# A change to a kernel

A Trainium2 kernel in raw Bass. Each change is traced through the code before it is run; then its result is given, and at the end why.

## The inputs

From the reference program:

~~~python
kernel_name = 'mk_macaron_d1_jaxref_r8_1b28fb'
~~~

The reference program's inputs, by name, type and shape:

~~~text
L0_attn_x: float32 [4, 512, 128]
L0_attn_in_proj_w: float32 [772, 128]
L0_attn_conv_w: float32 [512, 4]
L0_attn_conv_b: float32 [512]
L0_attn_dt_bias: float32 [4]
L0_attn_A_log: float32 [4]
L0_attn_D: float32 [4]
L0_attn_norm_w: float32 [256]
L0_attn_out_proj_w: float32 [128, 256]
L0_attn_ln_w: float32 [128]
L0_attn_ln_b: float32 [128]
L0_ffn_Wr: float32 [128, 8]
L0_ffn_br: float32 [8]
L0_ffn_W1: float32 [8, 128, 512]
L0_ffn_b1: float32 [8, 512]
L0_ffn_W2: float32 [8, 512, 128]
L0_ffn_b2: float32 [8, 128]
~~~

## The kernel

This version passes the check below. Parts that the changes do not touch are left out, as marked.

~~~python
import concourse.bass as bass
from concourse import mybir
from contextlib import ExitStack
F32 = mybir.dt.float32
BF16 = mybir.dt.bfloat16
I32 = mybir.dt.int32
U32 = mybir.dt.uint32
ALU = mybir.AluOpType
ACT = mybir.ActivationFunctionType
AX = mybir.AxisListType
ds = bass.ds
P = 128
BATCH, SEQ, D = 4, 512, 128
TOK = BATCH * SEQ
NT = TOK // P
NC = SEQ // P
NE, HID, KTOP = 8, 512, 2
HC = HID // P
NG = KTOP * NT
SLOT_TILES = NG + NE - 1
TRIO = 3
TURNS = SLOT_TILES // TRIO
assert SLOT_TILES % TRIO == 0
W1W = HID + HC
INNER, STATE, HEADS, HD, TAPS = 256, 128, 4, 64, 4
CONV = INNER + 2 * STATE
IC = INNER // P
VECS = NE * HC + CONV // P + IC
EPS = 1e-5
LEAST_DECAY = -100.0
RSQRT_SEED = float(0x5F3759DF)
Z0, DT0, X0 = 0, INNER, INNER + HEADS
WCOLS = 2 * INNER + 2 * STATE + HEADS
class Steps:
    def __init__(self, engine, sem):
        self.engine, self.sem, self.base, self.n, self.fixed = engine, sem, 0, 0, 0
    def done(self, instruction):
        instruction.then_inc(self.sem, 1)
        self.n += 1
    def settle(self):
        self.engine.wait_ge(self.sem, self.base + self.n)
    def link(self, instruction):
        self.done(instruction)
        self.settle()
    def enter(self, i, per):
        self.fixed = self.base + self.n
        self.base, self.n, self.per = self.fixed + i * per, 0, per
    def leave(self, count):
        assert self.n == self.per, (self.n, self.per)
        self.base, self.n = self.fixed + count * self.per, 0
BLOCKS = (2, 3, 0, 1, 4, 5)
def early(turn):
    return isinstance(turn, int) and turn == 0
def in_steps(engine, ahead):
    def step(turn, u):
        for k in sorted(ahead, reverse=True):
            t, w = turn + (u + k) // TRIO, (u + k) % TRIO
            if not (isinstance(t, int) and t >= TURNS):
                ahead[k](t, w)
    for j in range(max(ahead)):
        for k in sorted(ahead, reverse=True):
            if j < k:
                ahead[k](0, j)
    for u in range(TRIO):
        step(0, u)
    with engine.Fori(1, TURNS - 1) as turn:
        for u in range(TRIO):
            step(turn, u)
    for u in range(TRIO):
        step(TURNS - 1, u)
def row(tensor, t):
    return tensor[:, ds(t, 1), :].rearrange("p a c -> p (a c)")
def macaron_block(nc, x, in_proj_w, conv_w, conv_b, dt_bias, A_log, D_skip, norm_w, out_proj_w,
                  ln_w, ln_b, Wr, br, W1, b1, W2, b2, out):
    ctx = ExitStack()
    with ctx:
        def sb(name, shape, dt=F32):
            return ctx.enter_context(nc.sbuf_tensor(name, shape, dt))
        def sem(name):
            return ctx.enter_context(nc.semaphore(name))
        X = sb("X", [P, NT, D])
        XN = sb("XN", [P, NT, D])
        XNT = sb("XNT", [P, TOK])
# ... lines 84 to 91 left out
        WT = sb("WT", [P, WCOLS])
# ... lines 93 to 104 left out
        ident = sb("ident", [P, P])
        ones = sb("ones", [P, P])
        upto = sb("upto", [P, P])
        after = sb("after", [P, P])
# ... lines 109 to 160 left out
        XG = [sb(f"XG{u}", [P, D]) for u in range(TRIO)]
        XT = [sb(f"XT{u}", [P, P]) for u in range(TRIO)]
        W1B = [sb(f"W1B{u}", [P, W1W]) for u in range(TRIO)]
        H = [sb(f"H{u}", [P, HC, P]) for u in range(TRIO)]
        YS = [sb(f"YS{u}", [P, D]) for u in range(TRIO)]
# ... lines 166 to 168 left out
        sp = [sb(f"sp{k}", [P, NT, HEADS]) for k in range(5)]
        dt = sb("dt", [P, NT, HEADS])
        la = sb("la", [P, NT, HEADS])
        decay = sb("decay", [P, 3, NT, HEADS])
# ... lines 173 to 179 left out
        gm = [sb(f"gm{u}", [P, P]) for u in range(2)]
        seg_rhs = [sb(f"seg_rhs{u}", [P, HEADS, P]) for u in range(2)]
        eseg = [sb(f"eseg{u}", [P, HEADS, P]) for u in range(2)]
        mix = [sb(f"mix{u}", [P, HEADS, P]) for u in range(2)]
        S = sb("S", [P, INNER])
        yi = sb("yi", [P, INNER])
        yt = [sb(f"yt{u}", [P, INNER]) for u in range(2)]
        y2T = sb("y2T", [P, NC, IC, P])
        sq = [sb(f"sq{u}", [P, IC, P]) for u in range(2)]
        O = sb("O", [P, NT, D + 1])
        res, fin = Y1, Y2
        PS = [ctx.enter_context(nc.psum_tensor(f"PS{i}", [P, 512], F32)) for i in range(8)]
        xn_dram = nc.dram_tensor("xn_rows", [TOK, D], F32, kind="Internal").ap()
        y_dram = nc.dram_tensor("y_rows", [KTOP * TOK + SLOT_TILES * P, D], F32, kind="Internal").ap()
# ... lines 194 to 207 left out
        s_xnt = sem("s_xnt")
# ... lines 209 to 233 left out
        s_sp = sem("s_sp")
        s_spe = sem("s_spe")
        s_la = sem("s_la")
        s_dec = sem("s_dec")
        s_dece = sem("s_dece")
# ... lines 239 to 244 left out
        s_trb = sem("s_trb")
        s_seg = sem("s_seg")
        s_bt = sem("s_bt")
        s_es = sem("s_es")
        s_xd = sem("s_xd")
        s_xe = sem("s_xe")
        s_gmm = sem("s_gmm")
        s_mix = sem("s_mix")
# ... lines 253 to 260 left out
        s_oc = sem("s_oc")
# ... lines 262 to 265 left out
        N_CONST = 11
        N_PARAMS = 12 + 2 * IC
        WR, PARAMS, WEIGHTS = 16 * 2, 16 * N_PARAMS, 16 * 3
# ... lines 269 to 313 left out
        def _(pool):
# ... lines 315 to 339 left out
            def experts(layer):
                pool.wait_ge(s_xnd, 16 * BATCH * (layer + 1))
                pool.wait_ge(s_rows, layer + 1)
                def gather(j):
                    u = j % TRIO
                    if j >= TRIO:
                        pool.wait_ge(s_xt, layer * SLOT_TILES + j - TRIO + 1)
                    g.indirect_dma_start(out=XG[u][:], out_offset=None, in_=xn_dram,
                                         in_offset=bass.IndirectOffsetOnAxis(ap=rows_in[:, j:j + 1], axis=0)
                                         ).then_inc(s_gath[u], 16)
                def scatter(j):
                    u = j % TRIO
                    pool.wait_ge(s_yc, layer * SLOT_TILES + j + 1)
                    g.indirect_dma_start(out=y_dram, in_=YS[u][:], in_offset=None,
                                         out_offset=bass.IndirectOffsetOnAxis(ap=rows_out[:, j:j + 1], axis=0)
                                         ).then_inc(s_sc[u], 16)
                ahead = TRIO + 2
                for j in range(ahead):
                    gather(j)
                for j in range(SLOT_TILES):
                    if j + ahead < SLOT_TILES:
                        gather(j + ahead)
                    scatter(j)
            def mixer():
                def segments(q, u):
                    if not (isinstance(q, int) and q < 2):
                        pool.wait_ge(s_seg, q - 1)
                    g.tensor_tensor(seg_rhs[u][:], upto[:].unsqueeze(1).broadcast_to([P, HEADS, P]),
                                    row(la, q).unsqueeze(2).broadcast_to([P, HEADS, P]), ALU.mult).then_inc(s_segr, 1)
                def mixing(q, u):
                    pool.wait_ge(s_gmm, q + 1)
                    pool.wait_ge(s_es, q + 1)
                    if not (isinstance(q, int) and q < 2):
                        pool.wait_ge(s_yp, q - 1)
                    g.tensor_tensor(mix[u][:], eseg[u][:], gm[u][:].unsqueeze(1).broadcast_to([P, HEADS, P]),
                                    ALU.mult).then_inc(s_mix, 1)
                pool.wait_ge(s_la, 1)
                segments(0, 0)
                segments(1, 1)
                pool.wait_ge(s_par, PARAMS)
                for k in range(BATCH):
                    xb = X[:, k * NC:(k + 1) * NC, :]
                    g.tensor_tensor(xb, xb, lnb[:].unsqueeze(1).broadcast_to([P, NC, D]), ALU.add).then_inc(s_lnb, 1)
                for u in range(2):
                    segments(2 + u, u)
                    mixing(u, u)
                with pool.Fori(1, NT // 2 - 1) as turn:
                    for u in range(2):
                        segments(2 * turn + 2 + u, u)
                        mixing(2 * turn + u, u)
                for u in range(2):
                    mixing(NT - 2 + u, u)
# ... lines 392 to 394 left out
        @block.tensor
        def _(pe):
            mm = nc.tensor.matmul
            def norm_project(n, rhs, width):
                def small(g):
                    pe.wait_ge(s_xnt, BATCH * n + g + 1)
                    for t in range(g * NC, (g + 1) * NC):
                        last = mm(PS[2][:, t * width:(t + 1) * width], XNT[:, t * P:(t + 1) * P], rhs,
                                  start=True, stop=True)
                    return last
                for g in range(BATCH):
                    pe.wait_ge(s_xn, NT * n + (g + 1) * NC)
                    if g >= 2:
                        pe.wait_ge(s_xnt, BATCH * n + g - 1)
                    for c in range(NC):
                        last = nc.tensor.transpose(PS[g % 2][:, c * P:(c + 1) * P], XN[:, g * NC + c, :], ident[:])
                    last.then_inc(s_lnT, 1)
                    if g:
                        small(g - 1)
                small(BATCH - 1).then_inc(s_small, 1)
            def weights():
                pe.wait_ge(s_par, PARAMS)
                for c in range(4):
                    nc.tensor.transpose(PS[6][:, c * P:(c + 1) * P], in_rows[:, c, :], ident[:])
                for c in range(2):
                    nc.tensor.transpose(PS[7][:, c * P:(c + 1) * P], in_rows[:, 4 + c, :], ident[:])
                nc.tensor.transpose(PS[7][:, 256:256 + HEADS], in_rows_dt[:], ident[0:HEADS, 0:HEADS])
                nc.tensor.transpose(PS[7][:, 260:260 + VECS], vec_rows[:], ident[0:VECS, 0:VECS])
                for c in range(IC):
                    last = nc.tensor.transpose(PS[5][:, c * P:(c + 1) * P], out_rows[:, c * P:(c + 1) * P], ident[:])
                last.then_inc(s_prep, 1)
            def experts(layer):
# ... lines 427 to 455 left out
                def down(turn, u):
# ... lines 457 to 462 left out
                    for c in range(HC):
                        last = mm(PS[1][:, 0:D], H[u][:, c, :], W2S[:, ds(e, 1), c, :].rearrange("p a d -> p (a d)"),
                                  start=(c == 0), stop=(c == HC - 1))
                    last.then_inc(s_y, 1)
                in_steps(pe, {2: turned, 1: up, 0: down})
            def mixer():
                pe.wait_ge(s_la, 1)
                flat = la[:].rearrange("p t h -> p (t h)")
                for k, m in enumerate((upto, after, ones)):
                    last = mm(PS[3][:, k * NT * HEADS:(k + 1) * NT * HEADS], m[:], flat, start=True, stop=True)
                last.then_inc(s_dec, 1)
                pe.wait_ge(s_dece, 1)
                def project(n, m):
                    k = BLOCKS[m]
                    if m >= 2:
                        pe.wait_ge(s_cv, n * TAPS + (m - 1))
                    elif n is not 0:
                        pe.wait_ge(s_silu, n * 6 - 1 + m)
                    w0 = X0 + k * P if k < TAPS else Z0 + (k - TAPS) * P
                    mm(PS[m % 2][:], WT[:, w0:w0 + P], XNT[:, ds(n * SEQ, SEQ)], start=True,
                       stop=True).then_inc(s_proj, 1)
                def segments(q, u):
                    pe.wait_ge(s_segr, q + 1)
                    if q is not 0:
                        pe.wait_ge(s_es, q)
                    mm(PS[5][:], after[:], seg_rhs[u][:].rearrange("p h t -> p (h t)"), start=True,
                       stop=True).then_inc(s_seg, 1)
                def batch(b, last_batch=False):
                    first = isinstance(b, int) and b == 0
                    def s1(c):
                        q = b * NC + c
                        tile = slice(c * P, (c + 1) * P)
                        if c == 0:
                            pe.wait_ge(s_silu, b * 6 + TAPS)
                        if not (first and c == 0):
                            pe.wait_ge(s_gmm, q)
                        for i in range(IC):
                            nc.tensor.transpose(PS[2][:, i * P:(i + 1) * P], conv[i][:, tile], ident[:])
                        mm(PS[2][:, 2 * P:3 * P], conv[2][:, tile], conv[3][:, tile], start=True,
                           stop=True).then_inc(s_tr, 1)
                        if c < NC - 1:
                            if not (first and c == 0):
                                pe.wait_ge(s_bt, b * (NC - 1) + c)
                            if not first and c == 0:
                                pe.wait_ge(s_oc, q - 1)
                            nc.tensor.transpose(PS[4][:, 2 * P:3 * P], conv[2][:, tile], ident[:]).then_inc(s_trb, 1)
                    def s2(c):
                        q = b * NC + c
                        tile = slice(c * P, (c + 1) * P)
                        u = c % 2
                        if not (first and c == 0):
                            pe.wait_ge(s_yt, q)
                        for i in range(IC):
                            mm(PS[6][:, i * P:(i + 1) * P], conv[i][:, tile], diagD[:, i, :], start=(i == 0),
                               stop=False, skip_group_check=True)
                        pe.wait_ge(s_mix, q + 1)
                        pe.wait_ge(s_xd, q + 1)
                        for h in range(HEADS):
                            last = mm(PS[6][:, h * HD:(h + 1) * HD], mix[u][:, h, :], xdt[u][:, h * HD:(h + 1) * HD],
                                      start=False, stop=True, skip_group_check=True)
                        if c:
                            pe.wait_ge(s_S, b * (NC - 1) + c)
                            last = mm(PS[6][:, INNER:2 * INNER], conv[3][:, tile], S[:], start=True, stop=True,
                                      skip_group_check=True)
                        last.then_inc(s_yp, 1)
                        if c < NC - 1:
                            pe.wait_ge(s_bt, b * (NC - 1) + c + 1)
                            pe.wait_ge(s_xe, b * (NC - 1) + c + 1)
                            if not (first and c == 0):
                                pe.wait_ge(s_S, b * (NC - 1) + c)
                            mm(PS[3][:, 0:INNER], btok[u][:], xend[u][:], start=True, stop=True).then_inc(s_u, 1)
                    def s3(c):
                        q = b * NC + c
                        pe.wait_ge(s_yt, q + 1)
                        if not (first and c == 0):
                            pe.wait_ge(s_y2, q)
                        for i in range(IC):
                            last = nc.tensor.transpose(PS[7][:, i * P:(i + 1) * P], yt[c % 2][:, i * P:(i + 1) * P], ident[:])
                        last.then_inc(s_yT, 1)
                    s1(0)
                    for c in range(NC):
                        if c + 1 < NC:
                            s1(c + 1)
                        if not last_batch:
                            if c == 0:
                                project(b + 1, 0)
                            project(b + 1, c + 1)
                        s2(c)
                        if not (last_batch and c >= NC - 2):
                            segments(b * NC + c + 2, c % 2)
                        if c:
                            s3(c - 1)
                        if c == 1:
                            if not first:
                                pe.wait_ge(s_bt, (b + 1) * (NC - 1))
                                project_out(b * NC - 1, NC - 1)
                        elif c:
                            if c == 2:
                                pe.wait_ge(s_bt, (b + 1) * (NC - 1))
                            project_out(b * NC + c - 2, c - 2)
                    if not last_batch:
                        project(b + 1, TAPS + 1)
                    s3(NC - 1)
                    project_out(b * NC + NC - 2, NC - 2)
                def project_out(q, c):
                    pe.wait_ge(s_y2, q + 1)
                    if q is not 0:
                        pe.wait_ge(s_oc, q)
                    for i in range(IC):
                        mm(PS[4][:, 0:D], y2T[:, c, i, :], WoT[:, i, :], start=(i == 0), stop=(i == IC - 1))
                    pe.wait_ge(s_sq, q + 1)
                    for i in range(IC):
                        last = mm(PS[4][:, D:D + 1], sq[c % 2][:, i, :], ones[:, 0:1], start=(i == 0), stop=(i == IC - 1))
                    last.then_inc(s_o, 1)
                segments(0, 0)
                segments(1, 1)
                for m in range(TAPS + 2):
                    project(0, m)
                batch(0)
                with pe.Fori(1, BATCH - 1) as b:
                    batch(b)
                batch(BATCH - 1, True)
                project_out(NT - 1, NC - 1)
            pe.wait_ge(s_const, N_CONST)
            pe.wait_ge(s_wr, WR)
            norm_project(0, WrS[:], NE)
            weights()
            experts(0)
            norm_project(1, WT[:, DT0:DT0 + HEADS], HEADS)
            mixer()
            norm_project(2, WrS[:], NE)
            experts(1)
        @block.scalar
        def _(act):
            A = nc.scalar.activation
            st = Steps(act, s_act)
            def norm_project(n):
                for g in range(BATCH):
                    act.wait_ge(s_lnT, BATCH * n + g + 1)
                    A(XNT[:, g * SEQ:(g + 1) * SEQ], PS[g % 2][:], ACT.Copy).then_inc(s_xnt, 1)
            def weights():
                act.wait_ge(s_prep, 1)
                act.wait_ge(s_par, PARAMS)
                st.done(A(WT[:, Z0:Z0 + INNER], PS[6][:, 0:INNER], ACT.Copy))
                st.done(A(WT[:, X0:X0 + INNER], PS[6][:, INNER:2 * INNER], ACT.Copy))
                st.done(A(WT[:, X0 + INNER:X0 + CONV], PS[7][:, 0:2 * P], ACT.Copy))
                st.done(A(WT[:, DT0:DT0 + HEADS], PS[7][:, 256:256 + HEADS], ACT.Copy))
                st.done(A(W1S[:, :, HID:W1W], PS[7][:, 260:260 + NE * HC].rearrange("p (e c) -> p e c", e=NE), ACT.Copy))
                st.done(A(cb[:], PS[7][:, 260 + NE * HC:260 + NE * HC + TAPS], ACT.Copy))
                st.done(A(nw[:], PS[7][:, 260 + NE * HC + TAPS:260 + VECS], ACT.Copy))
                st.done(A(expA[:], alog[:], ACT.Exp))
                st.settle()
                st.done(A(WoT[:, 0, :], PS[5][:, 0:P], ACT.Copy, scale=nw[:, 0:1]))
                st.settle()
                A(WoT[:, 1, :], PS[5][:, P:2 * P], ACT.Copy, scale=nw[:, 1:2]).then_inc(s_w1s, 1)
            def experts(layer):
                act.wait_ge(s_gd, layer + 1)
                A(ge[:], gd[:], ACT.Exp).then_inc(s_ge, 1)
                act.wait_ge(s_te, layer + 1)
                act.wait_ge(s_w1s, 1)
                B0 = layer * SLOT_TILES
                act.wait_ge(s_w, WEIGHTS)
                def weights_of(turn, u):
                    j = turn * TRIO + u
                    e = act.value_load(te_i[0:1, ds(j, 1)], min_val=0, max_val=NE - 1)
                    if not early(turn):
                        act.wait_ge(s_upb, B0 + j - TRIO + 1)
                        act.wait_ge(s_ra, B0 + j - TRIO + 1)
                        act.wait_ge(s_rb, B0 + j - TRIO + 1)
                    A(W1B[u][:], W1S[:, ds(e, 1), :].rearrange("p a h -> p (a h)"), ACT.Copy).then_inc(s_w1, 1)
                def relu(turn, u):
                    j = turn * TRIO + u
                    act.wait_ge(s_upb, B0 + j + 1)
                    act.wait_ge(s_w1, B0 + j + 1)
                    if not early(turn):
                        act.wait_ge(s_y, B0 + j - TRIO + 1)
                    for c in range(2):
                        last = A(H[u][:, 2 + c, :], PS[2 + TRIO + u][:, c * P:(c + 1) * P], ACT.Relu,
                                 bias=W1B[u][:, HID + 2 + c:HID + 3 + c])
                    last.then_inc(s_rb, 1)
                in_steps(act, {2: weights_of, 1: relu})
            def mixer():
                act.wait_ge(s_sp, 1)
                A(sp[1][:], sp[0][:], ACT.Exp, scale=-1.0).then_inc(s_spe, 1)
                act.wait_ge(s_dec, 1)
                A(decay[:].rearrange("p k t h -> p (k t h)"), PS[3][:, 0:3 * NT * HEADS], ACT.Exp).then_inc(s_dece, 1)
                def tap(n, m):
                    k = BLOCKS[m]
                    act.wait_ge(s_proj, n * 6 + (m + 1))
                    if n is not 0:
                        act.wait_ge(s_silu, n * 6 - 6 + (m + 1))
                    A(acc[m][:], PS[m % 2][:], ACT.Identity, bias=cb[:, k:k + 1],
                      scale=cw[:, k, TAPS - 1:TAPS]).then_inc(s_tap, 1)
                def silu(n, m):
                    if m < TAPS:
                        act.wait_ge(s_cv, n * TAPS + (m + 1))
                        if n is not 0:
                            act.wait_ge(s_yp, n * NC)
                        A(conv[BLOCKS[m]][:], acc[m][:], ACT.Silu).then_inc(s_silu, 1)
                    else:
                        act.wait_ge(s_proj, n * 6 + (m + 1))
                        if n is not 0:
                            act.wait_ge(s_y2, n * NC)
                        A(gz[:, m - TAPS, :], PS[m % 2][:], ACT.Silu).then_inc(s_silu, 1)
                def decays(q, u):
                    act.wait_ge(s_seg, q + 1)
                    if not (isinstance(q, int) and q < 2):
                        act.wait_ge(s_mix, q - 1)
                    A(eseg[u][:].rearrange("p h t -> p (h t)"), PS[5][:], ACT.Exp).then_inc(s_es, 1)
                def copy_out(q):
                    act.wait_ge(s_o, q + 1)
                    A(row(O, q), PS[4][:, 0:D + 1], ACT.Copy).then_inc(s_oc, 1)
                def batch(b, last_batch=False):
                    first = isinstance(b, int) and b == 0
                    def copy_b(c):
                        act.wait_ge(s_trb, b * (NC - 1) + (c + 1))
                        if c >= 2:
                            act.wait_ge(s_u, b * (NC - 1) + (c - 1))
                        elif not first:
                            act.wait_ge(s_u, b * (NC - 1))
                        A(btok[c % 2][:], PS[4][:, 2 * P:3 * P], ACT.Copy).then_inc(s_bt, 1)
                    def squares(c):
                        q = b * NC + c
                        act.wait_ge(s_y2, q + 1)
                        if not (first and c < 2):
                            act.wait_ge(s_o, q - 1)
                        A(sq[c % 2][:], y2T[:, c, :, :], ACT.Square).then_inc(s_sq, 1)
                    copy_b(0)
                    for c in range(NC):
                        if c + 1 < NC - 1:
                            copy_b(c + 1)
                        if not last_batch:
                            tap(b + 1, c)
                        if not (last_batch and c >= NC - 2):
                            decays(b * NC + c + 2, c % 2)
                        if c:
                            squares(c - 1)
                        if not (first and c == 1) and c:
                            copy_out(b * NC + c - 2)
                    if not last_batch:
                        for m in range(TAPS):
                            silu(b + 1, m)
                    squares(NC - 1)
                    copy_out(b * NC + NC - 2)
                    if not last_batch:
                        for m in (TAPS, TAPS + 1):
                            silu(b + 1, m)
                decays(0, 0)
                decays(1, 1)
                for m in range(TAPS):
                    tap(0, m)
                for m in range(TAPS + 2):
                    silu(0, m)
                batch(0)
                with act.Fori(1, BATCH - 1) as b:
                    batch(b)
                batch(BATCH - 1, True)
                copy_out(NT - 1)
            norm_project(0)
            weights()
            experts(0)
            norm_project(1)
            mixer()
            norm_project(2)
            experts(1)
        @block.vector
        def _(dve):
            v = nc.vector
            st = Steps(dve, s_dve)
            def rsqrt(r, val, tmp):
                st.link(v.tensor_scalar(r.bitcast(I32), val.bitcast(I32), -0.5, RSQRT_SEED, ALU.mult, ALU.add))
                for _ in range(3):
                    st.link(v.tensor_tensor(tmp, r, r, ALU.mult))
                    st.link(v.scalar_tensor_tensor(out=tmp, in0=tmp, scalar=-0.5, in1=val, op0=ALU.mult, op1=ALU.mult))
                    st.link(v.scalar_tensor_tensor(out=r, in0=tmp, scalar=1.5, in1=r, op0=ALU.add, op1=ALU.mult))
# ... lines 738 to 753 left out
            def parameters():
                dve.wait_ge(s_par, PARAMS)
                dve.wait_ge(s_w1s, 1)
                for c in range(IC):
                    st.done(v.tensor_scalar(diagD[:, c, :], ident[:], Dch[:, c:c + 1], None, ALU.mult))
                st.settle()
# ... lines 760 to 830 left out
            def experts(layer):
                B0 = layer * SLOT_TILES
                dve.wait_ge(s_te, layer + 1)
                dve.wait_ge(s_w, WEIGHTS)
                def copy_xt(turn, u):
                    j = turn * TRIO + u
                    dve.wait_ge(s_xt, B0 + j + 1)
                    if not early(turn):
                        dve.wait_ge(s_upb, B0 + j - TRIO + 1)
                    v.tensor_copy(XT[u][:], PS[0][:, 0:P]).then_inc(s_xtc, 1)
                def relu(turn, u):
                    j = turn * TRIO + u
                    dve.wait_ge(s_upa, B0 + j + 1)
                    dve.wait_ge(s_w1, B0 + j + 1)
                    for c in range(2):
                        last = v.tensor_scalar(H[u][:, c, :], PS[2 + u][:, c * P:(c + 1) * P],
                                               W1B[u][:, HID + c:HID + c + 1], 0.0, ALU.add, ALU.max)
                    last.then_inc(s_ra, 1)
                def add_bias(turn, u):
                    j = turn * TRIO + u
                    e = dve.value_load(te_i[0:1, ds(j, 1)], min_val=0, max_val=NE - 1)
                    dve.wait_ge(s_y, B0 + j + 1)
                    if not early(turn):
                        dve.wait_ge(s_sc[u], 16 * (layer * TURNS + turn))
                    v.tensor_tensor(YS[u][:], PS[1][:, 0:D], row(B2S, e), ALU.add).then_inc(s_yc, 1)
                in_steps(dve, {2: copy_xt, 1: relu, 0: add_bias})
                for g in range(BATCH):
                    dve.wait_ge(s_yl[g], 32 * (layer + 1))
                    for t in range(g * NC, (g + 1) * NC):
                        st.done(v.scalar_tensor_tensor(out=X[:, t, :], in0=Y1[:, t, :], scalar=gate[:, 0, t:t + 1],
                                                       in1=X[:, t, :], op0=ALU.mult, op1=ALU.add))
                    st.settle()
                    for t in range(g * NC, (g + 1) * NC):
                        last = v.scalar_tensor_tensor(out=X[:, t, :], in0=Y2[:, t, :], scalar=gate[:, 1, t:t + 1],
                                                      in1=X[:, t, :], op0=ALU.mult, op1=ALU.add)
                    last.then_inc(s_comb, 1)
                dve.wait_ge(s_comb, BATCH * (layer + 1))
            def time_steps():
                dve.wait_ge(s_small, 2)
                st.link(v.tensor_tensor(dtr[:], PS[2][:, 0:NT * HEADS].rearrange("p (t h) -> p t h", h=HEADS),
                                        dtb[:].unsqueeze(1).broadcast_to([P, NT, HEADS]), ALU.add))
                v.scalar_tensor_tensor(out=sp[0][:], in0=dtr[:], scalar=-1.0, in1=dtr[:], op0=ALU.mult,
                                       op1=ALU.max).then_inc(s_sp, 1)
                dve.wait_ge(s_spe, 1)
                e, z, z2, p = sp[1][:], sp[2][:], sp[3][:], sp[4][:]
                st.link(v.tensor_scalar(z2, e, 2.0, None, ALU.add))
                st.link(v.reciprocal(z, z2))
                st.link(v.tensor_tensor(z, z, e, ALU.mult))
                st.link(v.tensor_tensor(z2, z, z, ALU.mult))
                st.link(v.tensor_scalar(p, z2, 1.0 / 17, None, ALU.mult))
                for k in (15, 13, 11, 9, 7, 5, 3):
                    st.link(v.scalar_tensor_tensor(out=p, in0=p, scalar=1.0 / k, in1=z2, op0=ALU.add, op1=ALU.mult))
                st.link(v.scalar_tensor_tensor(out=p, in0=p, scalar=1.0, in1=z, op0=ALU.add, op1=ALU.mult))
                st.link(v.tensor_scalar(z, dtr[:], 0.0, None, ALU.max))
                st.link(v.scalar_tensor_tensor(out=dt[:], in0=p, scalar=2.0, in1=z, op0=ALU.mult, op1=ALU.add))
                dve.wait_ge(s_w1s, 1)
                st.link(v.tensor_tensor(la[:], dt[:], expA[:].unsqueeze(1).broadcast_to([P, NT, HEADS]), ALU.mult))
                v.tensor_scalar(la[:], la[:], -1.0, LEAST_DECAY, ALU.mult, ALU.max).then_inc(s_la, 1)
                dve.wait_ge(s_dece, 1)
                st.link(v.tensor_tensor(dtd[:], dt[:], decay[:, 1, :, :], ALU.mult))
            def mixer():
                time_steps()
                def by_head(tensor, q):
                    return row(tensor, q).unsqueeze(2).broadcast_to([P, HEADS, HD])
                def heads(ap):
                    return ap.rearrange("p (h d) -> p h d", h=HEADS)
                def taps(n, m):
                    k = BLOCKS[m]
                    dve.wait_ge(s_tap, n * TAPS + (m + 1))
                    for j in range(TAPS - 1):
                        back = TAPS - 1 - j
                        last = v.scalar_tensor_tensor(out=acc[m][:, back:SEQ], in0=PS[m % 2][:, 0:SEQ - back],
                                                      scalar=cw[:, k, j:j + 1], in1=acc[m][:, back:SEQ],
                                                      op0=ALU.mult, op1=ALU.add)
                        if j < TAPS - 2:
                            st.link(last)
                    last.then_inc(s_cv, 1)
                def by_chunk(k, q):
                    return (decay[:, k, ds(q, 1), :].rearrange("p a h -> p (a h)").unsqueeze(2)
                            .broadcast_to([P, HEADS, HD]))
                def batch(b, last_batch=False):
                    first = isinstance(b, int) and b == 0
                    def d1(c):
                        q = b * NC + c
                        u = c % 2
                        dve.wait_ge(s_tr, q + 1)
                        if not (first and c < 2):
                            dve.wait_ge(s_yp, q - 1)
                        v.tensor_tensor(heads(xdt[u][:]), heads(PS[2][:, 0:INNER]), by_head(dt, q),
                                        ALU.mult).then_inc(s_xd, 1)
                        if c < NC - 1:
                            if c >= 2:
                                dve.wait_ge(s_u, b * (NC - 1) + (c - 1))
                            elif not first:
                                dve.wait_ge(s_u, b * (NC - 1))
                            v.tensor_tensor(heads(xend[u][:]), heads(PS[2][:, 0:INNER]), by_head(dtd, q),
                                            ALU.mult).then_inc(s_xe, 1)
                        if not (first and c < 2):
                            dve.wait_ge(s_mix, q - 1)
                        v.tensor_tensor(gm[u][:], PS[2][:, INNER:INNER + P], upto[:], ALU.mult).then_inc(s_gmm, 1)
                    def d2(c):
                        q = b * NC + c
                        u = c % 2
                        dve.wait_ge(s_yp, q + 1)
                        if c < NC - 1:
                            dve.wait_ge(s_u, b * (NC - 1) + (c + 1))
                            if c:
                                st.link(v.tensor_tensor(heads(S[:]), heads(S[:]), by_chunk(2, q), ALU.mult))
                                v.tensor_tensor(S[:], S[:], PS[3][:, 0:INNER], ALU.add).then_inc(s_S, 1)
                            else:
                                v.tensor_copy(S[:], PS[3][:, 0:INNER]).then_inc(s_S, 1)
                            dve.wait_ge(s_S, b * (NC - 1) + (c + 1))
                        if not (first and c < 2):
                            dve.wait_ge(s_yT, q - 1)
                        if c:
                            st.link(v.tensor_tensor(heads(yi[:]), heads(PS[6][:, INNER:2 * INNER]), by_chunk(0, q),
                                                    ALU.mult))
                            v.tensor_tensor(yt[u][:], yi[:], PS[6][:, 0:INNER], ALU.add).then_inc(s_yt, 1)
                        else:
                            v.tensor_copy(yt[u][:], PS[6][:, 0:INNER]).then_inc(s_yt, 1)
                    def d3(c):
                        q = b * NC + c
                        dve.wait_ge(s_yT, q + 1)
                        if c == 0:
                            dve.wait_ge(s_silu, (b + 1) * 6)
                        if not first:
                            dve.wait_ge(s_o, q - NC + 1)
                        v.tensor_tensor(y2T[:, c, :, :], PS[7][:, 0:INNER].rearrange("p (i t) -> p i t", i=IC),
                                        gz[:, :, c * P:(c + 1) * P], ALU.mult).then_inc(s_y2, 1)
                    d1(0)
                    for c in range(NC):
                        if c + 1 < NC:
                            d1(c + 1)
                        if not last_batch:
                            taps(b + 1, c)
                        d2(c)
                        if c:
                            d3(c - 1)
                    d3(NC - 1)
                for m in range(TAPS):
                    taps(0, m)
                before = st.n
                batch(0)
                steps = st.n - before
# ... lines 975 to 978 left out
                batch(BATCH - 1, True)
                dve.wait_ge(s_oc, NT)
                st.link(v.tensor_scalar(rv[:], O[:, :, D], 1.0 / INNER, EPS, ALU.mult, ALU.add))
                rsqrt(rs[:], rv[:], rt[:])
# ... lines 983 to 1018 left out
_INS = ["L0_attn_x", "L0_attn_in_proj_w", "L0_attn_conv_w", "L0_attn_conv_b", "L0_attn_dt_bias", "L0_attn_A_log",
        "L0_attn_D", "L0_attn_norm_w", "L0_attn_out_proj_w", "L0_attn_ln_w", "L0_attn_ln_b", "L0_ffn_Wr", "L0_ffn_br",
        "L0_ffn_W1", "L0_ffn_b1", "L0_ffn_W2", "L0_ffn_b2"]
def kernel(**inputs):
# ... lines 1023 to 1028 left out
    for name in _INS:
        a = _np.ascontiguousarray(inputs[name])
        arrays[f"in_{name}"] = a
        args.append(nc.dram_tensor(f"in_{name}", a.shape, _mybir.dt.from_np(a.dtype), kind="ExternalInput").ap())
    out = nc.dram_tensor("out_x", (BATCH, SEQ, D), F32, kind="ExternalOutput").ap()
# ... lines 1034 to 1037 left out
~~~

## The check

Each version is built for the chip and then run in the instruction-level simulator with its race detector on. The run must end, and the outputs must be finite and agree with the reference within bounds. A version can fail by a data race, a semaphore race, a deadlock, NaN or inf, wrong values, a read of memory that it has not written, or a refusal by the build. The simulator fills memory that was never written with NaN and refuses most reads of bytes that still belong to an earlier tile.

## Change 1, to the kernel above

~~~diff
--- before.py
+++ after.py
@@ -51,6 +51,8 @@
 BLOCKS = (2, 3, 0, 1, 4, 5)
 def early(turn):
     return isinstance(turn, int) and turn == 0
+def beyond(i, n):
+    return not (isinstance(i, int) and i < n)
 def in_steps(engine, ahead):
     def step(turn, u):
         for k in sorted(ahead, reverse=True):
@@ -181,6 +183,7 @@
         seg_rhs = [sb(f"seg_rhs{u}", [P, HEADS, P]) for u in range(2)]
         eseg = [sb(f"eseg{u}", [P, HEADS, P]) for u in range(2)]
         mix = [sb(f"mix{u}", [P, HEADS, P]) for u in range(2)]
+        spare = sb("spare", [P, 1])
         S = sb("S", [P, INNER])
         yi = sb("yi", [P, INNER])
         yt = [sb(f"yt{u}", [P, INNER]) for u in range(2)]
@@ -362,14 +365,14 @@
                     scatter(j)
             def mixer():
                 def segments(q, u):
-                    if not (isinstance(q, int) and q < 2):
+                    if beyond(q, 2):
                         pool.wait_ge(s_seg, q - 1)
                     g.tensor_tensor(seg_rhs[u][:], upto[:].unsqueeze(1).broadcast_to([P, HEADS, P]),
                                     row(la, q).unsqueeze(2).broadcast_to([P, HEADS, P]), ALU.mult).then_inc(s_segr, 1)
                 def mixing(q, u):
                     pool.wait_ge(s_gmm, q + 1)
                     pool.wait_ge(s_es, q + 1)
-                    if not (isinstance(q, int) and q < 2):
+                    if beyond(q, 2):
                         pool.wait_ge(s_yp, q - 1)
                     g.tensor_tensor(mix[u][:], eseg[u][:], gm[u][:].unsqueeze(1).broadcast_to([P, HEADS, P]),
                                     ALU.mult).then_inc(s_mix, 1)
@@ -395,7 +398,7 @@
         @block.tensor
         def _(pe):
             mm = nc.tensor.matmul
-            def norm_project(n, rhs, width):
+            def norm_project(n, rhs, width, besides=None):
                 def small(g):
                     pe.wait_ge(s_xnt, BATCH * n + g + 1)
                     for t in range(g * NC, (g + 1) * NC):
@@ -404,13 +407,13 @@
                     return last
                 for g in range(BATCH):
                     pe.wait_ge(s_xn, NT * n + (g + 1) * NC)
-                    if g >= 2:
-                        pe.wait_ge(s_xnt, BATCH * n + g - 1)
                     for c in range(NC):
-                        last = nc.tensor.transpose(PS[g % 2][:, c * P:(c + 1) * P], XN[:, g * NC + c, :], ident[:])
+                        last = nc.tensor.transpose(PS[3 + g][:, c * P:(c + 1) * P], XN[:, g * NC + c, :], ident[:])
                     last.then_inc(s_lnT, 1)
                     if g:
                         small(g - 1)
+                        if besides:
+                            besides(g)
                 small(BATCH - 1).then_inc(s_small, 1)
             def weights():
                 pe.wait_ge(s_par, PARAMS)
@@ -466,24 +469,18 @@
                     last.then_inc(s_y, 1)
                 in_steps(pe, {2: turned, 1: up, 0: down})
             def mixer():
-                pe.wait_ge(s_la, 1)
-                flat = la[:].rearrange("p t h -> p (t h)")
-                for k, m in enumerate((upto, after, ones)):
-                    last = mm(PS[3][:, k * NT * HEADS:(k + 1) * NT * HEADS], m[:], flat, start=True, stop=True)
-                last.then_inc(s_dec, 1)
-                pe.wait_ge(s_dece, 1)
                 def project(n, m):
                     k = BLOCKS[m]
                     if m >= 2:
                         pe.wait_ge(s_cv, n * TAPS + (m - 1))
-                    elif n is not 0:
+                    elif beyond(n, 1):
                         pe.wait_ge(s_silu, n * 6 - 1 + m)
                     w0 = X0 + k * P if k < TAPS else Z0 + (k - TAPS) * P
                     mm(PS[m % 2][:], WT[:, w0:w0 + P], XNT[:, ds(n * SEQ, SEQ)], start=True,
                        stop=True).then_inc(s_proj, 1)
                 def segments(q, u):
                     pe.wait_ge(s_segr, q + 1)
-                    if q is not 0:
+                    if beyond(q, 1):
                         pe.wait_ge(s_es, q)
                     mm(PS[5][:], after[:], seg_rhs[u][:].rearrange("p h t -> p (h t)"), start=True,
                        stop=True).then_inc(s_seg, 1)
@@ -494,8 +491,10 @@
                         tile = slice(c * P, (c + 1) * P)
                         if c == 0:
                             pe.wait_ge(s_silu, b * 6 + TAPS)
-                        if not (first and c == 0):
-                            pe.wait_ge(s_gmm, q)
+                        if c:
+                            pe.wait_ge(s_xe, b * (NC - 1) + c)
+                        elif not first:
+                            pe.wait_ge(s_xd, q)
                         for i in range(IC):
                             nc.tensor.transpose(PS[2][:, i * P:(i + 1) * P], conv[i][:, tile], ident[:])
                         mm(PS[2][:, 2 * P:3 * P], conv[2][:, tile], conv[3][:, tile], start=True,
@@ -504,7 +503,9 @@
                             if not (first and c == 0):
                                 pe.wait_ge(s_bt, b * (NC - 1) + c)
                             if not first and c == 0:
-                                pe.wait_ge(s_oc, q - 1)
+                                pe.wait_ge(s_oc, q - 2)
+                            if not first and c == 2:
+                                pe.wait_ge(s_oc, q - 3)
                             nc.tensor.transpose(PS[4][:, 2 * P:3 * P], conv[2][:, tile], ident[:]).then_inc(s_trb, 1)
                     def s2(c):
                         q = b * NC + c
@@ -540,33 +541,28 @@
                             last = nc.tensor.transpose(PS[7][:, i * P:(i + 1) * P], yt[c % 2][:, i * P:(i + 1) * P], ident[:])
                         last.then_inc(s_yT, 1)
                     s1(0)
+                    if not last_batch:
+                        project(b + 1, 0)
+                        project(b + 1, 1)
                     for c in range(NC):
                         if c + 1 < NC:
                             s1(c + 1)
-                        if not last_batch:
-                            if c == 0:
-                                project(b + 1, 0)
+                        if c and not last_batch:
                             project(b + 1, c + 1)
                         s2(c)
                         if not (last_batch and c >= NC - 2):
                             segments(b * NC + c + 2, c % 2)
                         if c:
                             s3(c - 1)
-                        if c == 1:
-                            if not first:
-                                pe.wait_ge(s_bt, (b + 1) * (NC - 1))
-                                project_out(b * NC - 1, NC - 1)
-                        elif c:
-                            if c == 2:
-                                pe.wait_ge(s_bt, (b + 1) * (NC - 1))
-                            project_out(b * NC + c - 2, c - 2)
+                        if not (first and c < 2):
+                            pe.wait_ge(s_bt, b * (NC - 1) + min(c + 2, NC - 1))
+                            project_out(b * NC + c - 2, (c - 2) % NC)
                     if not last_batch:
                         project(b + 1, TAPS + 1)
                     s3(NC - 1)
-                    project_out(b * NC + NC - 2, NC - 2)
                 def project_out(q, c):
                     pe.wait_ge(s_y2, q + 1)
-                    if q is not 0:
+                    if beyond(q, 1):
                         pe.wait_ge(s_oc, q)
                     for i in range(IC):
                         mm(PS[4][:, 0:D], y2T[:, c, i, :], WoT[:, i, :], start=(i == 0), stop=(i == IC - 1))
@@ -574,21 +570,28 @@
                     for i in range(IC):
                         last = mm(PS[4][:, D:D + 1], sq[c % 2][:, i, :], ones[:, 0:1], start=(i == 0), stop=(i == IC - 1))
                     last.then_inc(s_o, 1)
+                norm_project(1, WT[:, DT0:DT0 + HEADS], HEADS, lambda g: project(0, g - 1))
+                for m in range(BATCH - 1, TAPS + 2):
+                    project(0, m)
+                pe.wait_ge(s_la, 1)
+                flat = la[:].rearrange("p t h -> p (t h)")
+                for k, m in enumerate((upto, after, ones)):
+                    last = mm(PS[3][:, k * NT * HEADS:(k + 1) * NT * HEADS], m[:], flat, start=True, stop=True)
+                last.then_inc(s_dec, 1)
                 segments(0, 0)
                 segments(1, 1)
-                for m in range(TAPS + 2):
-                    project(0, m)
+                pe.wait_ge(s_dece, 1)
                 batch(0)
                 with pe.Fori(1, BATCH - 1) as b:
                     batch(b)
                 batch(BATCH - 1, True)
+                project_out(NT - 2, NC - 2)
                 project_out(NT - 1, NC - 1)
             pe.wait_ge(s_const, N_CONST)
             pe.wait_ge(s_wr, WR)
             norm_project(0, WrS[:], NE)
             weights()
             experts(0)
-            norm_project(1, WT[:, DT0:DT0 + HEADS], HEADS)
             mixer()
             norm_project(2, WrS[:], NE)
             experts(1)
@@ -596,10 +599,12 @@
         def _(act):
             A = nc.scalar.activation
             st = Steps(act, s_act)
-            def norm_project(n):
+            def norm_project(n, besides=None):
                 for g in range(BATCH):
                     act.wait_ge(s_lnT, BATCH * n + g + 1)
-                    A(XNT[:, g * SEQ:(g + 1) * SEQ], PS[g % 2][:], ACT.Copy).then_inc(s_xnt, 1)
+                    A(XNT[:, g * SEQ:(g + 1) * SEQ], PS[3 + g][:], ACT.Copy).then_inc(s_xnt, 1)
+                    if g and besides:
+                        besides(g)
             def weights():
                 act.wait_ge(s_prep, 1)
                 act.wait_ge(s_par, PARAMS)
@@ -642,36 +647,34 @@
                     last.then_inc(s_rb, 1)
                 in_steps(act, {2: weights_of, 1: relu})
             def mixer():
-                act.wait_ge(s_sp, 1)
-                A(sp[1][:], sp[0][:], ACT.Exp, scale=-1.0).then_inc(s_spe, 1)
-                act.wait_ge(s_dec, 1)
-                A(decay[:].rearrange("p k t h -> p (k t h)"), PS[3][:, 0:3 * NT * HEADS], ACT.Exp).then_inc(s_dece, 1)
                 def tap(n, m):
                     k = BLOCKS[m]
                     act.wait_ge(s_proj, n * 6 + (m + 1))
-                    if n is not 0:
+                    if beyond(n, 1):
                         act.wait_ge(s_silu, n * 6 - 6 + (m + 1))
                     A(acc[m][:], PS[m % 2][:], ACT.Identity, bias=cb[:, k:k + 1],
                       scale=cw[:, k, TAPS - 1:TAPS]).then_inc(s_tap, 1)
                 def silu(n, m):
                     if m < TAPS:
                         act.wait_ge(s_cv, n * TAPS + (m + 1))
-                        if n is not 0:
+                        if beyond(n, 1):
                             act.wait_ge(s_yp, n * NC)
                         A(conv[BLOCKS[m]][:], acc[m][:], ACT.Silu).then_inc(s_silu, 1)
                     else:
                         act.wait_ge(s_proj, n * 6 + (m + 1))
-                        if n is not 0:
+                        if beyond(n, 1):
                             act.wait_ge(s_y2, n * NC)
                         A(gz[:, m - TAPS, :], PS[m % 2][:], ACT.Silu).then_inc(s_silu, 1)
                 def decays(q, u):
                     act.wait_ge(s_seg, q + 1)
-                    if not (isinstance(q, int) and q < 2):
+                    if beyond(q, 2):
                         act.wait_ge(s_mix, q - 1)
                     A(eseg[u][:].rearrange("p h t -> p (h t)"), PS[5][:], ACT.Exp).then_inc(s_es, 1)
                 def copy_out(q):
                     act.wait_ge(s_o, q + 1)
                     A(row(O, q), PS[4][:, 0:D + 1], ACT.Copy).then_inc(s_oc, 1)
+                def load_exp():
+                    st.done(A(spare[:], ones[:, 0:1], ACT.Exp))
                 def batch(b, last_batch=False):
                     first = isinstance(b, int) and b == 0
                     def copy_b(c):
@@ -695,33 +698,44 @@
                             tap(b + 1, c)
                         if not (last_batch and c >= NC - 2):
                             decays(b * NC + c + 2, c % 2)
+                        if c == NC - 1:
+                            if not last_batch:
+                                for m in range(TAPS):
+                                    silu(b + 1, m)
                         if c:
                             squares(c - 1)
-                        if not (first and c == 1) and c:
+                        if not (first and c < 2):
                             copy_out(b * NC + c - 2)
-                    if not last_batch:
-                        for m in range(TAPS):
-                            silu(b + 1, m)
                     squares(NC - 1)
-                    copy_out(b * NC + NC - 2)
                     if not last_batch:
                         for m in (TAPS, TAPS + 1):
                             silu(b + 1, m)
+                        load_exp()
+                norm_project(1, lambda g: tap(0, g - 1))
+                for m in range(BATCH - 1, TAPS):
+                    tap(0, m)
+                act.wait_ge(s_sp, 1)
+                A(sp[1][:], sp[0][:], ACT.Exp, scale=-1.0).then_inc(s_spe, 1)
+                for m in range(TAPS + 2):
+                    silu(0, m)
+                load_exp()
+                act.wait_ge(s_dec, 1)
+                A(decay[:].rearrange("p k t h -> p (k t h)"), PS[3][:, 0:3 * NT * HEADS], ACT.Exp).then_inc(s_dece, 1)
                 decays(0, 0)
                 decays(1, 1)
-                for m in range(TAPS):
-                    tap(0, m)
-                for m in range(TAPS + 2):
-                    silu(0, m)
+                before = st.n
                 batch(0)
+                steps = st.n - before
                 with act.Fori(1, BATCH - 1) as b:
+                    st.enter(b - 1, steps)
                     batch(b)
+                    st.leave(BATCH - 2)
                 batch(BATCH - 1, True)
+                copy_out(NT - 2)
                 copy_out(NT - 1)
             norm_project(0)
             weights()
             experts(0)
-            norm_project(1)
             mixer()
             norm_project(2)
             experts(1)
@@ -865,12 +879,14 @@
                                                       in1=X[:, t, :], op0=ALU.mult, op1=ALU.add)
                     last.then_inc(s_comb, 1)
                 dve.wait_ge(s_comb, BATCH * (layer + 1))
-            def time_steps():
+            def time_steps(while_exp, before):
+                before()
                 dve.wait_ge(s_small, 2)
                 st.link(v.tensor_tensor(dtr[:], PS[2][:, 0:NT * HEADS].rearrange("p (t h) -> p t h", h=HEADS),
                                         dtb[:].unsqueeze(1).broadcast_to([P, NT, HEADS]), ALU.add))
                 v.scalar_tensor_tensor(out=sp[0][:], in0=dtr[:], scalar=-1.0, in1=dtr[:], op0=ALU.mult,
                                        op1=ALU.max).then_inc(s_sp, 1)
+                while_exp()
                 dve.wait_ge(s_spe, 1)
                 e, z, z2, p = sp[1][:], sp[2][:], sp[3][:], sp[4][:]
                 st.link(v.tensor_scalar(z2, e, 2.0, None, ALU.add))
@@ -889,7 +905,6 @@
                 dve.wait_ge(s_dece, 1)
                 st.link(v.tensor_tensor(dtd[:], dt[:], decay[:, 1, :, :], ALU.mult))
             def mixer():
-                time_steps()
                 def by_head(tensor, q):
                     return row(tensor, q).unsqueeze(2).broadcast_to([P, HEADS, HD])
                 def heads(ap):
@@ -915,6 +930,9 @@
                         u = c % 2
                         dve.wait_ge(s_tr, q + 1)
                         if not (first and c < 2):
+                            dve.wait_ge(s_mix, q - 1)
+                        v.tensor_tensor(gm[u][:], PS[2][:, INNER:INNER + P], upto[:], ALU.mult).then_inc(s_gmm, 1)
+                        if not (first and c < 2):
                             dve.wait_ge(s_yp, q - 1)
                         v.tensor_tensor(heads(xdt[u][:]), heads(PS[2][:, 0:INNER]), by_head(dt, q),
                                         ALU.mult).then_inc(s_xd, 1)
@@ -925,9 +943,6 @@
                                 dve.wait_ge(s_u, b * (NC - 1))
                             v.tensor_tensor(heads(xend[u][:]), heads(PS[2][:, 0:INNER]), by_head(dtd, q),
                                             ALU.mult).then_inc(s_xe, 1)
-                        if not (first and c < 2):
-                            dve.wait_ge(s_mix, q - 1)
-                        v.tensor_tensor(gm[u][:], PS[2][:, INNER:INNER + P], upto[:], ALU.mult).then_inc(s_gmm, 1)
                     def d2(c):
                         q = b * NC + c
                         u = c % 2
@@ -961,14 +976,14 @@
                     for c in range(NC):
                         if c + 1 < NC:
                             d1(c + 1)
+                        d2(c)
+                        if c and c < NC - 1:
+                            d3(c - 1)
                         if not last_batch:
                             taps(b + 1, c)
-                        d2(c)
-                        if c:
-                            d3(c - 1)
+                    d3(NC - 2)
                     d3(NC - 1)
-                for m in range(TAPS):
-                    taps(0, m)
+                time_steps(lambda: taps(0, 3), lambda: [taps(0, m) for m in range(TAPS - 1)])
                 before = st.n
                 batch(0)
                 steps = st.n - before
~~~

### Trace

1. Hunks in order.
 - `beyond(i, n)` replaces the `is not 0` and `isinstance` tests.
 - `spare` [P,1] is added.
 - PE/ACT `norm_project` use PS[3+g] instead of PS[g%2], drop the `s_xnt` g-1 wait, and gain `besides`.
 - PE `mixer` runs `norm_project(1)` with project(0,0..2), then project(0,3..5), the decay matmuls, segments, and the `s_dece` wait.
 - s1 waits on `s_xe`/`s_xd` instead of `s_gmm`, with new `s_oc` thresholds.
 - project(b+1,0..1) move up; project_out lags two chunks.
 - ACT moves taps into the norm, silu before the decay, copy_out two chunks late, and adds `load_exp` with enter/leave.
 - DVE: d1 computes gm first, d2 and d3 come before taps, and taps(0,*) sit inside `time_steps`.

2. `beyond`: for q=0, `beyond(0,1)` is False; for q=1 or a register expression it is True. This matches every test it replaces.

3. Norm banks 3..6: may a bank still be in use? Inside one norm each bank is written once, so the dropped wait guarded nothing that remains. `small(3)` waits `s_xnt` at BATCH*n+4, so all four ACT reads are finished before PE goes on to `weights()` (banks 5,6,7) or the decay matmul (bank 3). Entering n=1, `s_xn` follows the combine, hence `s_yl`, the scatters, `s_y`, and the relu reads that H needs. Entering n=2, DVE has passed `dve.wait_ge(s_oc, NT)`. The DVE norm body is left out, but its place after these waits follows from its use of X. Closed.

4. Startup order: can the interleaving lock? PE g=1: transposes, small(0) (`s_xnt` 5), project(0,0) reading XNT[:,0:512], written at g=0. ACT g=1: copy, then tap(0,0) on `s_proj` 1. g=2: project(0,1) to PS[1], tap(0,1) on 2. g=3: project(0,2) needs `s_cv` 1; DVE `before()` runs taps(0,0) on `s_tap` 1, with no `s_small` needed yet. tap(0,2) gets `s_proj` 3. Then small(3) raises `s_small`. PE project(0,3) needs cv 2, project(0,4) cv 3; project(0,5) needs cv 4, from `while_exp` taps(0,3), whose tap(0,3) precedes ACT's `s_sp` wait. silu(0,0..5) get cv 1..4 and proj 5, 6. DVE computes la after `s_spe`; PE passes `s_la`, sends `s_dec`; ACT raises `s_dece`. segments(1,1) needs `s_es` 1, from decays(0,0), which does not need PE past `s_dece`. No cycle.

5. Early project reads WT before `s_la`. WT is written in ACT `weights()`, which settles before WoT and `s_w1s`. ACT waits on `s_w1s` in experts, and PE later waits on ACT's `s_w1` and `s_xnt` chains. Ordered. cb precedes the same settle.

6. PS[2] reuse. d1 now issues gm, xdt, xend. s1(c≥1) waits `s_xe` b*3+c: chunk c-1 gives exactly that count and xend is DVE's last read. At c=0, `s_xd` q = 4b is the last read of chunk 3, which has no xend. VectorE is strict FIFO by the Trainium skill's TensorE page, so the last increment covers the earlier reads. The first s1(0) follows `s_la`, which follows the dtr read.

7. PS[4] holds btok transposes (cols 256:384) and project_out (0:129), so PE writes must avoid ACT reads over the bank, as the Trainium skill's PSUM page says collisions go by bank and quadrant. Batch b:
 - s1(0) waits bt 3b and oc 4b-2. The last project_out issued is 4b-3, so its copy is covered.
 - s1(1) waits bt 3b+1; no project_out lies between.
 - c=0: project_out(4b-2) waits bt 3b+2, covering copies 0 and 1.
 - s1(2) waits bt 3b+2 and oc 4b-1, covering copy_out(4b-2).
 - c=1,2,3: project_out waits bt 3b+3 and `s_oc` q.
 Batch 0 issues no project_out before c=2. Tail: 14 and 15 wait oc 14 and 15. All closed.

8. y2T, sq indices: (c-2)%4 gives 2,3,0,1, matching q%4. d3(2) waits `s_o` 4b-1, met by project_out(4b-2) at c=0; d3(3) waits 4b, met at c=1. squares(0) of batch 1 waits o 3, squares(1) o 4; project_out(3) needs oc 3, and ACT's copy_out(2) is at c=0, earlier.

9. Steady deadlock check, batch 0. PE project(1,0), (1,1) wait silu 5, 6, done. c=0: ACT copy_b(1), tap(1,0), decays(2) on seg 3; PE s2(0), segments(2). DVE d2(0) then taps(1,0). c=1: project(1,2) needs cv 5; s2(1), segments(3) (es 3), s3(0); d3(0) then taps(1,1). c=2: project(1,3) needs cv 6, then project_out(0) needs y2 1, sq 1. c=3: project(1,4) needs cv 7; s2(3) gives yp 4; segments(5) gives seg 6. ACT decays(5), silus wait cv 8; DVE d2(3) then taps(1,3) supply it. d3(2), squares(2), copy_out(1) follow; PE project_out(1) needs only sq 2 and oc 1. project(1,5), s3(3) on y2 3, then squares(3) on y2 4 and o 2, silu(1,4), (1,5). Nothing waits forward.
 Middle b=1: project(2,0) needs silu 11, the previous batch's end. Last: no project, no silu, segments only at c<2, decays likewise; copy_out(12), (13) in the loop, 14, 15 after. `s_oc` reaches 16.

10. Overwrites: conv by silu(b+1,m) waits `s_yp` 4(b+1), after every s2 read of the batch. gz waits `s_y2` 4(b+1). PS[0] for project(b+1,0) waits silu(b,4); PS[1] waits silu(b,5). acc waits `s_silu`. gm waits `s_mix` q-1 and xdt `s_yp` q-1, still ahead of their writes. yt waits `s_yT` q-1. Closed.

11. `load_exp`: reads `ones`, ready because PE waits `s_const` before `s_lnT`, which ACT waits on. Are repeated ACT writes to spare a race? Between two of them ACT's `s_bt` passes through PE s2 to `s_seg` and back to decays, so the earlier write is finished. Steps: one per batch; `enter(b - 1, 1)`, `leave(2)` assert 1 == 1; no settle follows. DVE's step count per batch is unchanged by reordering. Space grows by one small column.

12. Weighing: no fault found. The riskiest new access is the btok transpose into PS[4] among delayed project_outs; `pe.wait_ge(s_oc, q - 3)` and the `min(c + 2, NC - 1)` bt wait close it. What remains is the left-out DVE norm code. A pass is expected.

Verdict before the run: it passes the check (chance of passing: 88 in 100).

### Result

The version passed the check.

## Why change 1 passed

A near version failed with a data race:

~~~text
PsumBankConflict: PSUM bank conflict (core 0): Activation READ(PS4) and the earlier PE WRITE(PS4) both use PSUM bank 4, partitions 0-31, and nothing orders them: the earlier instruction is PE instruction #567 and engine Activation is only synchronized with PE instructions through #563.
Prior Instruction I-1712 :  PE Matmult wait:S[s_bt]>=R[PE_tmp_1695] out=[dt.float32@PS4_set+256:[[512, 128], [1, 128]]] in=[dt.float32@ident_set:[[128, 128], [1, 128]], dt.float32@conv2_set+256:[[512, 128], [1, 128]]] start_tensor_calc=True stop_tensor_calc=True is_transpose=True tile_size=(128, 128) tile_position=(0, 0)  update:S[s_trb]++1
[cut]
~~~

From that version to this one:

~~~diff
--- before.py
+++ after.py
@@ -505,4 +505,6 @@
                             if not first and c == 0:
                                 pe.wait_ge(s_oc, q - 2)
+                            if not first and c == 2:
+                                pe.wait_ge(s_oc, q - 3)
                             nc.tensor.transpose(PS[4][:, 2 * P:3 * P], conv[2][:, tile], ident[:]).then_inc(s_trb, 1)
                     def s2(c):
~~~

The easiest place to break is PSUM bank 4. It holds the conv2 transposes, columns 256 to 383, and `project_out`'s columns 0 to 128.

The change lets `project_out(b * NC + c - 2, (c - 2) % NC)` run at c=0 of a later batch, before that batch's third transpose. In s1(2), q is 4b+2. Its `s_bt` wait is 3b+2, which covers only `copy_b(1)`; ACT issues `copy_out(4b-2)` after that. The added `pe.wait_ge(s_oc, q - 3)` waits for 4b-1, exactly the count that copy gives.

The near version differs only in lacking this wait. Its message names a PE transpose of `conv2_set+256`, the third chunk, into `PS4_set+256`, against an Activation READ(PS4). That read is likely `copy_out(4b-2)`: `copy_b(2)` waits on this transpose through `s_trb`, and `copy_out(4b-1)` waits on a later `project_out`.

The original kernel waited `s_bt` at `(b + 1) * (NC - 1)` before its first `project_out` of a batch, so no transpose remained to meet a copy.

The deciding rule, from the message and the Trainium skill's PSUM page, goes by bank and partitions: disjoint columns do not help.

The trace in hindsight. Step 7 decided it: s1(2) waits "bt 3b+2 and oc 4b-1, covering copy_out(4b-2)", the wait whose absence the near version's run punishes.

Step 1 is false in "d2 and d3 come before taps": d3(2) and d3(3) come after `taps(b + 1, 3)`, as step 9 itself has it.

Step 9 is false in "project_out(1) needs only sq 2 and oc 1": it also waits `s_y2` 2 and `s_bt` 3, both reachable.

Steps 3, 5 and 11 lean in part on left-out lines (expert matmuls, DVE norm, writers of `ones`). The pass settles those doubts for the simulator; a chip run is not run.

To carry over. When a change lets a delayed matmul into a PSUM bank interleave with transposes into other columns of it, check that each PE write waits for the last issued copy out of that bank, by count, including copies the transposes' own semaphore does not cover.
